# A change to a kernel

A Trainium2 kernel in raw Bass. Each change is traced through the code before it is run; then its result is given, and at the end why.

## The inputs

From the reference program:

~~~python
kernel_name = 'mk_xattn_ffn_d1_seqx_r8_11b690'
~~~

The reference program's inputs, by name, type and shape:

~~~text
x: float32 [64, 128, 128]
ctx_1024: float32 [64, 77, 128]
L0_xattn_Wk: float32 [128, 128]
L0_xattn_Wv: float32 [128, 128]
L0_xattn_bv: float32 [128]
L0_xattn_Wq: float32 [128, 128]
L0_xattn_bq: float32 [128]
L0_xattn_Wo: float32 [128, 128]
L0_xattn_bo: float32 [128]
L0_ffn_w1s: float32 [128, 512]
L0_ffn_w2s: float32 [128, 512]
L0_ffn_w3s: float32 [512, 128]
L0_ffn_W1: float32 [8, 128, 512]
L0_ffn_W2: float32 [8, 128, 512]
L0_ffn_W3: float32 [8, 512, 128]
L0_ffn_Wg: float32 [128, 8]
~~~

## The kernel

This version passes the check below. Parts that the changes do not touch are left out, as marked.

~~~python
from collections import namedtuple
from contextlib import ExitStack
import numpy as np
import concourse.bass as bass
from concourse import mybir
F32 = mybir.dt.float32
F32R = mybir.dt.float32r
BF16 = mybir.dt.bfloat16
I32 = mybir.dt.int32
ALU = mybir.AluOpType
ACT = mybir.ActivationFunctionType
AX = mybir.AxisListType
P = 128
B, K, D = 64, 77, 128
G = 4
NG = B // G
E, F = 8, 512
NK = F // P
TOK = B * P
R = 2 * P
TILES = (TOK + E * (R - 1)) // R
ROW = 2 * D + 1
PAD_TILES = TOK // R + 1
LIST_TILES = E * PAD_TILES + 1
RING = 6
STAGES = 4
LATE = 4
EPS = 1e-5
SCALE = 1.0 / float(np.sqrt(np.float32(D)))
KC = K + E
VC = D + E
SC = K + 1
UP_BANKS = ((0, 4), (2, 3))
T_BANKS = (7, 1)
LAST_BANKS = (1, 5, 6, 7)
NOWHERE = 4 * TOK
QUOTA = (0,) * 2 + (4,) * 10 + (3,) * 4
HALVES = (2,) * 4 + (1,) * 8 + (0,) * 4
Step = namedtuple("Step", "n lap slot")
def step(h, off, ring):
    lap, slot = divmod(off, ring)
    return Step(h * ring + off, h + lap, slot)
def later_than(s, k):
    return not isinstance(s.n, int) or s.n >= k
def chunks(i):
    first = sum(QUOTA[:i])
    return range(first, first + QUOTA[i])
def halves(i):
    first = sum(HALVES[:i])
    return range(first, first + HALVES[i])
def is_late(g):
    return g >= NG - LATE
def xattn_moe(nc, x, ctx_t, keys_in, values_in, w1s, w2s, w3s, W1, W2, W3, out):
    x_v = x.rearrange("b p d -> p b d")
    out_v = out.rearrange("b p d -> p b d")
    out_rows = out.rearrange("b p d -> (b p) d")
    rows = nc.dram_tensor("token_rows", (LIST_TILES * R, ROW), F32).ap()
    with ExitStack() as stack:
        def sb(name, shape, dt=F32):
            return stack.enter_context(nc.sbuf_tensor(name, shape, dt))
        def sem(name):
            return stack.enter_context(nc.semaphore(name))
        bank = [stack.enter_context(nc.psum_tensor(f"bank{i}", [P, 512], F32)) for i in range(6)]
        xy = stack.enter_context(nc.psum_tensor("xy", [P, 1024], F32))
        bank += [xy[:, 0:512], xy[:, 512:1024]]
        w12 = sb("w12", [P, (E + 1) * 4 * F], F32R)
        w3 = sb("w3", [P, (E + 1) * NK * D])
        res = sb("res", [P, B, D])
        parts_s = sb("parts_s", [P, 4 * G * P], F32R)
        shi = [parts_s[:, i * G * P:(i + 1) * G * P] for i in (0, 1)]
# ... lines 71 to 94 left out
        spare = sb("spare", [1, E])
        iota_t = sb("iota_t", [1, TILES])
        te_f = sb("te_f", [1, TILES])
        to_f = sb("to_f", [1, TILES])
        te = sb("te", [1, TILES], I32)
        to = sb("to", [1, TILES], I32)
        with ExitStack() as early:
            def eb(name, shape, dt=F32):
                return early.enter_context(nc.sbuf_tensor(name, shape, dt))
            raw = [eb(f"raw{i}", [P, F]) for i in range(2)]
            cxT = [eb(f"cxT{i}", [P, G * K]) for i in range(2)]
            kT = eb("kT", [P, G * KC])
            pr = eb("pr", [P, G * SC])
            prT = eb("prT", [P, G * P])
            vb = eb("vb", [P, G * VC])
            fold_k = eb("fold_k", [P, P])
            fold_v = eb("fold_v", [P, VC])
            keys_s = eb("keys_s", [P, 2 * P + 2 + E])
            values_s = eb("values_s", [P, 2 * P + VC + 2 * SC])
            center = eb("center", [P, P])
            qsum = eb("qsum", [P, 1])
            qcol = eb("qcol", [P, 1])
            neghalf = eb("neghalf", [P, G])
            weight = eb("weight", [P, E])
            st1 = [eb(f"st1_{i}", [P, G, 3]) for i in range(2)]
            ve1 = [eb(f"ve1_{i}", [P, G]) for i in range(2)]
            rs1 = [eb(f"rs1_{i}", [P, G]) for i in range(2)]
            nt1 = [eb(f"nt1_{i}", [P, G]) for i in range(2)]
            nb1 = [eb(f"nb1_{i}", [P, G]) for i in range(2)]
            std1 = [eb(f"std1_{i}", [P, G]) for i in range(4)]
            st2 = [eb(f"st2_{i}", [P, G, 3]) for i in range(2)]
            ve2 = [eb(f"ve2_{i}", [P, G]) for i in range(2)]
            rs2 = [eb(f"rs2_{i}", [P, G]) for i in range(2)]
            nmx = eb("nmx", [P, G])
            rsm = [eb(f"rsm{i}", [P, G]) for i in range(2)]
            lgx = [eb(f"lgx{i}", [P, G, E]) for i in range(2)]
            lgw = eb("lgw", [P, G, E])
            lg = eb("lg", [P, G, E])
            best = eb("best", [P, G])
            is_best = eb("is_best", [P, G, E])
            win = eb("win", [P, G])
            warm = eb("warm", [P, 1])
            at_row = eb("at_row", [P, G, E])
            pos_f = eb("pos_f", [P, G])
            pos = [eb(f"pos{i}", [P, G], I32) for i in range(4)]
            stage = [eb(f"stage{i}", [P, G * ROW]) for i in range(STAGES)]
        w12_t = [sb(f"w12_t{i}", [P, 4 * F], F32R) for i in range(2)]
        ws_raw = sg[1][:, 0:2 * F]
        tcmp = xn[0][0:1, 0:TILES * E].rearrange("p (c e) -> p c e", e=E)
        tskip = xn[1][0:1, 0:TILES * E].rearrange("p (c e) -> p c e", e=E)
        spent = res[:, :, :].rearrange("p b d -> p (b d)")
        w3_t = [spent[:, i * F:(i + 1) * F] for i in range(2)]
        row_in = [spent[:, 2 * F + i * 2 * ROW:2 * F + (i + 1) * 2 * ROW].rearrange("p (j c) -> p j c", j=2)
                  for i in range(RING)]
        y_part = spent[:, 0:LATE * G * D]
        row_out = [t[:, i * R:(i + 1) * R] for t in row_buf for i in range(RING // 3)]
        ge = sge
        gg = [sg[1][:, i * NK * R:(i + 1) * NK * R] for i in range(2)]
        wk_s, wq_s = keys_s[:, 0:P], keys_s[:, P:2 * P]
        bcol, wg = keys_s[:, 2 * P:2 * P + 2], keys_s[:, 2 * P + 2:]
        wo_s, wv_s, woT = values_s[:, 0:P], values_s[:, P:2 * P], values_s[:, 2 * P:2 * P + VC]
        bv_pad, bo_pad = values_s[:, 2 * P + VC:2 * P + VC + SC], values_s[:, 2 * P + VC + SC:]
        names = """keys_loaded values_loaded wshared_loaded w3_loaded w3s_loaded
        pool_consts consts center_ready
        wgc_ps wgc_sb fold_k_ps qsum_ready qcol_ready fold_k_sb wog_ps wog_sb fold_v_ps fold_v_sb kconst_ready vconst_ready
        wsplit_hi wsplit_lo half_split half_hi
        stats1 ve1_ready rs1_ready nt1_ready nb1_ready std1_ready xn_ready xnT_ps xnT_sb kT_ps kT_sb v_ps v_sb
        scores_ps nmax_ready lgx_ready exp_done rsum_ready prT_ps prT_sb att_ps res_ready stats2 ve2_ready rstd2
        lg_step xy_read choice onehot ranks_ps ranks_read pos_summed pos_ready counted
        n2_ready n2T_ps hi_ready lo_ready gate_ps up_ps gelu_done inner_ready down_ps acc_ready
        id_staged zero_acc lists_full pads_ready tiles_ready padded
        xT_ps x_hi x_ready w12_copied w3_copied r_up_ps r_gelu r_inner r_down_ps r_out
        y_read_last y_read_first last_based first_based last_down last_out y_stored
        act_passed dve_passed pool_passed""".split()
        S = {n: sem(n) for n in names}
        T = namedtuple("Sems", names)(**S)
        x_loaded = [sem(f"x_loaded{i}") for i in range(2)]
        cx_loaded = [sem(f"cx_loaded{i}") for i in range(2)]
        raw_loaded = [sem(f"raw_loaded{i}") for i in range(2)]
        listed = [sem(f"listed{i}") for i in range(STAGES)]
        tile_loaded = [sem(f"tile_loaded{i}") for i in range(RING)]
        scattered = [sem(f"scattered{i}") for i in range(RING)]
        def b4(ap, w=D):
            return ap.rearrange("p (g d) -> p g d", g=G)
        def group(g):
            return slice(g * G, (g + 1) * G)
        def pair(g, q):
            return res[:, g * G + 2 * q:g * G + 2 * q + 2, :].rearrange("p b d -> p d b")
        def staged(g):
            return stage[g % STAGES][:, :].rearrange("p (g c) -> p g c", g=G)
        def laps(g, ring):
            return g // ring + 1
        def tile(h, off):
            return step(h, off, RING)
        def t_ahead(t, k):
            lap, slot = divmod(t.slot + k, RING)
            return Step(t.n + k, t.lap + lap, slot)
        def t_has(s, k):
            return s is None or 0 <= s + k < TILES
        first = RING + 2
        loops = (TILES - 2 - first) // RING
        def run_routed(eng, slot):
            for s in range(-1, first):
                slot(step(0, s, RING), s)
            with eng.Fori(0, loops) as h:
                for u in range(RING):
                    slot(tile(h, first + u), None)
            for s in range(first + loops * RING, TILES):
                slot(tile(0, s), s)
        def carry(eng, passed):
            eng.sem_inc(passed, 1)
        block = stack.enter_context(nc.Block())
        @block.sync
        def _(sp):
            def load_x(g):
                if g >= 2:
                    sp.wait_ge(T.stats1, g - 1)
                sp.dma_start(res[:, group(g), :], x_v[:, group(g), :]).then_inc(x_loaded[g % 2], 16)
            def load_ctx(g):
                if g >= 2:
                    sp.wait_ge(T.v_ps, g - 1)
                sp.dma_start(cxT[g % 2][:, :], ctx_t[:, g * G * K:(g + 1) * G * K]).then_inc(cx_loaded[g % 2], 16)
            def load_half(n):
                if n >= 2:
                    sp.wait_ge(T.half_split, n - 1)
                src = (W1, W2)[n % 2]
                sp.dma_start(raw[n % 2][:, :], src[n // 2, :, :]).then_inc(raw_loaded[n % 2], 16)
            load_x(0)
            load_ctx(0)
            load_x(1)
            load_ctx(1)
            for dst, src in ((0, w1s), (1, w2s)):
                sp.dma_start(ws_raw[:, dst * F:(dst + 1) * F], src).then_inc(T.wshared_loaded, 16)
            sp.dma_start(w3[:, E * NK * D:].rearrange("p (s d) -> p s d", d=D),
                         w3s.rearrange("(k p) d -> p k d", p=P)).then_inc(T.w3s_loaded, 16)
            for i in range(NG):
                if i + 2 < NG:
                    load_x(i + 2)
                    load_ctx(i + 2)
                for n in halves(i):
                    load_half(n)
            sp.dma_start(w3[:, 0:E * NK * D].rearrange("p (s d) -> p s d", d=D),
                         W3.rearrange("e (k p) d -> p (e k) d", p=P)).then_inc(T.w3_loaded, 16)
            def pad(row):
                sp.dma_start(rows[bass.ds(row, R), :].rearrange("(j p) c -> p j c", j=2),
                             padding[:, :].unsqueeze(1).to_broadcast([P, 2, ROW])).then_inc(T.padded, 16)
            pad(E * PAD_TILES * R)
            sp.wait_ge(T.pads_ready, 1)
            for e in range(E):
                pad(sp.value_load(pad_i[0:1, e:e + 1], min_val=0, max_val=(LIST_TILES - 1) * R))
            def load_tile(t, first=False):
                row = sp.value_load(to[0:1, bass.ds(t.n, 1)], min_val=0, max_val=(LIST_TILES - 1) * R)
                if first:
                    sp.wait_ge(T.padded, (E + 1) * 16)
                    for r in range(STAGES):
                        sp.wait_ge(listed[r], G * 16 * (NG // STAGES))
                if later_than(t, RING):
                    sp.wait_ge(scattered[t.slot], 32 * t.lap)
                sp.dma_start(row_in[t.slot], rows[bass.ds(row, R), :].rearrange("(j p) c -> p j c", j=2)
                             ).then_inc(tile_loaded[t.slot], 16)
            sp.wait_ge(T.tiles_ready, 1)
            for k in range(RING):
                load_tile(tile(0, k), first=k == 0)
            with sp.Fori(1, TILES // RING) as h:
                for u in range(RING):
                    load_tile(tile(h, u))
            for k in range(TILES // RING * RING, TILES):
                load_tile(tile(0, k))
            for r in range(RING):
                sp.wait_ge(scattered[r], 32 * ((TILES - r + RING - 1) // RING))
            cut = (LATE - 1) * G * D
            first, last = slice((NG - LATE) * G, (NG - 1) * G), slice((NG - 1) * G, NG * G)
            sp.dma_start(y_part[:, cut:].rearrange("p (b d) -> p b d", d=D), out_v[:, last, :]).then_inc(T.y_read_last, 16)
            sp.dma_start(y_part[:, 0:cut].rearrange("p (b d) -> p b d", d=D), out_v[:, first, :]).then_inc(T.y_read_first, 16)
            sp.wait_ge(T.first_based, 1)
            sp.dma_start(out_v[:, first, :], y_part[:, 0:cut].rearrange("p (b d) -> p b d", d=D)
                         ).then_inc(T.y_stored, 16)
            def store(j, n):
                at = cut + j * D
                sp.wait_ge(T.last_out, j + n)
                sp.dma_start(out_v[:, (NG - 1) * G + j:(NG - 1) * G + j + n, :],
                             y_part[:, at:at + n * D].rearrange("p (b d) -> p b d", d=D)).then_inc(T.y_stored, 16)
            store(0, 2)
            store(3, 1)
            sp.wait_ge(T.y_stored, 4 * 16)
        @block.gpsimd
        def _(pool):
            def const(ins):
                ins.then_inc(T.pool_consts, 1)
            const(nc.gpsimd.memset(ident, 0.0))
            const(nc.gpsimd.memset(center[:, :], -1.0 / P))
            const(nc.gpsimd.memset(ones_b[:, :], 1.0))
            const(nc.gpsimd.memset(neghalf[:, :], -0.5))
            const(nc.gpsimd.memset(ones_f[:, :], 1.0))
            for g in range(G):
                const(nc.gpsimd.iota(start_b[:, g, :], [[PAD_TILES * R // P, E]], base=0, channel_multiplier=0,
                                     allow_small_or_imprecise_dtypes=True))
            pool.wait_ge(T.pool_consts, 9)
            nc.gpsimd.affine_select(out=center[:, :], in_=center[:, :], compare_op=ALU.not_equal, fill=1.0 - 1.0 / P,
                                    base=0, pattern=[[-1, P]], channel_multiplier=1).then_inc(T.center_ready, 1)
            nc.gpsimd.affine_select(out=ident, in_=ident, compare_op=ALU.not_equal, fill=1.0, base=0,
                                    pattern=[[-1, P]], channel_multiplier=1).then_inc(T.consts, 1)
            def rstd1(g):
                pool.wait_ge(T.stats1, g + 1)
                nc.gpsimd.tensor_scalar(ve1[g % 2][:, :], st1[g % 2][:, :, 2], 1.0 / D, EPS, ALU.mult, ALU.add
                                        ).then_inc(T.ve1_ready, 1)
                pool.wait_ge(T.ve1_ready, g + 1)
                nc.gpsimd.tensor_tensor(rs1[g % 2][:, :], ve1[g % 2][:, :], neghalf[:, :], ALU.pow
                                        ).then_inc(T.rs1_ready, 1)
                pool.wait_ge(T.rs1_ready, g + 1)
                nc.gpsimd.tensor_tensor(nt1[g % 2][:, :], st1[g % 2][:, :, 1], rs1[g % 2][:, :], ALU.mult
                                        ).then_inc(T.nt1_ready, 1)
                nc.gpsimd.tensor_tensor(std1[g % 4][:, :], ve1[g % 2][:, :], rs1[g % 2][:, :], ALU.mult
                                        ).then_inc(T.std1_ready, 1)
                pool.wait_ge(T.nt1_ready, g + 1)
                nc.gpsimd.tensor_scalar(nb1[g % 2][:, :], nt1[g % 2][:, :], -1.0, 1.0, ALU.mult, ALU.add
                                        ).then_inc(T.nb1_ready, 1)
            def norm1(g):
                pool.wait_ge(T.nb1_ready, g + 1)
                if g >= 2:
                    pool.wait_ge(T.xnT_ps, g - 1)
                for j in range(G):
                    last = nc.gpsimd.tensor_scalar(b4(xn[g % 2][:, :])[:, j, :], res[:, g * G + j, :],
                                                   rs1[g % 2][:, j:j + 1], nb1[g % 2][:, j:j + 1], ALU.mult, ALU.add)
                last.then_inc(T.xn_ready, 1)
            rstd1(0)
            norm1(0)
            nc.gpsimd.affine_select(out=tri[:, :], in_=ones_b[:, :], compare_op=ALU.is_gt, fill=0.0, base=0,
                                    pattern=[[1, P]], channel_multiplier=-1).then_inc(T.consts, 1)
            nc.gpsimd.affine_select(out=rest[:, :], in_=ones_b[:, :], compare_op=ALU.is_ge, fill=0.0, base=0,
                                    pattern=[[-1, P]], channel_multiplier=1).then_inc(T.consts, 1)
            const(nc.gpsimd.memset(padding[:, 0:2 * D], 0.0))
            const(nc.gpsimd.memset(padding[:, 2 * D:ROW].bitcast(I32), NOWHERE))
            const(nc.gpsimd.iota(weight[:, :], [[-1, E]], base=E, channel_multiplier=0,
                                 allow_small_or_imprecise_dtypes=True))
            const(nc.gpsimd.iota(start_e[:, :], [[PAD_TILES * R, E]], base=0, channel_multiplier=0,
                                 allow_small_or_imprecise_dtypes=True))
            const(nc.gpsimd.iota(iota_t[:, :], [[1, TILES]], base=0, channel_multiplier=0,
                                 allow_small_or_imprecise_dtypes=True))
            const(nc.gpsimd.iota(numbers[:, :], [[P, B]], base=0, channel_multiplier=1))
            rstd1(1)
            norm1(1)
            def split(n):
                base = n // 2 * 4 * F + n % 2 * 2 * F
                hi = w12[:, base:base + F]
                pool.wait_ge(raw_loaded[n % 2], 16 * laps(n, 2))
                nc.gpsimd.tensor_copy(hi, raw[n % 2][:, :]).then_inc(T.half_hi, 1)
                pool.wait_ge(T.half_hi, n + 1)
                nc.gpsimd.tensor_tensor(w12[:, base + F:base + 2 * F], raw[n % 2][:, :], hi.bitcast(F32), ALU.subtract
                                        ).then_inc(T.half_split, 1)
            def rstd2(g):
                pool.wait_ge(T.stats2, g + 1)
                nc.gpsimd.tensor_scalar(ve2[g % 2][:, :], st2[g % 2][:, :, 2], 1.0 / D, EPS, ALU.mult, ALU.add
                                        ).then_inc(T.ve2_ready, 1)
                pool.wait_ge(T.ve2_ready, g + 1)
                nc.gpsimd.tensor_tensor(rs2[g % 2][:, :], ve2[g % 2][:, :], neghalf[:, :], ALU.pow
                                        ).then_inc(T.rstd2, 1)
            def number_rows(g):
                if g >= STAGES:
                    pool.wait_ge(listed[g % STAGES], G * 16 * laps(g - STAGES, STAGES))
                nc.gpsimd.tensor_copy(staged(g).bitcast(I32)[:, :, 2 * D], numbers[:, group(g)]
                                      ).then_inc(T.id_staged, 1)
                if is_late(g):
                    nc.gpsimd.memset(staged(g)[:, :, 0:D], 0.0).then_inc(T.zero_acc, 1)
            def to_lists(g):
                pool.wait_ge(T.id_staged, g + 1)
                if is_late(g):
                    pool.wait_ge(T.zero_acc, g - (NG - LATE) + 1)
                else:
                    pool.wait_ge(T.acc_ready, g + 1)
                pool.wait_ge(T.pos_ready, g + 1)
                pool.wait_ge(T.n2_ready, g + 1)
                for j in range(G):
                    nc.gpsimd.indirect_dma_start(
                        rows, bass.IndirectOffsetOnAxis(ap=pos[g % 4][:, j:j + 1], axis=0),
                        stage[g % STAGES][:, j * ROW:(j + 1) * ROW], None, bounds_check=E * PAD_TILES * R - 1,
                        oob_is_err=False).then_inc(listed[g % STAGES], 16)
            for i in range(NG):
                if i >= 4:
                    to_lists(i - 4)
                if i >= 1:
                    rstd2(i - 1)
                if i >= 2 and is_late(i - 2):
                    to_lists(i - 2)
                for n in halves(i)[0:1]:
                    split(n)
                if i + 2 < NG:
                    rstd1(i + 2)
                    norm1(i + 2)
                if i >= 1:
                    number_rows(i - 1)
                for n in halves(i)[1:]:
                    split(n)
            to_lists(NG - 2)
            rstd2(NG - 1)
            number_rows(NG - 1)
            to_lists(NG - 1)
            def slot(t, s):
                if t_has(s, 0):
                    for j in range(2):
                        pool.wait_ge(T.r_out, 2 * t.n + j + 1)
                        carry(pool, T.pool_passed)
                        nc.gpsimd.indirect_dma_start(
                            out_rows, bass.IndirectOffsetOnAxis(ap=row_in[t.slot][:, j, 2 * D:ROW].bitcast(I32), axis=0),
                            row_out[t.slot][:, j * D:(j + 1) * D], None, bounds_check=TOK - 1, oob_is_err=False
                        ).then_inc(scattered[t.slot], 16)
            run_routed(pool, slot)
        @block.scalar
        def _(act):
            act.dma_start(keys_s[:, :], keys_in).then_inc(T.keys_loaded, 16)
            act.dma_start(values_s[:, :], values_in).then_inc(T.values_loaded, 16)
            act.wait_ge(T.wgc_sb, 1)
            nc.scalar.copy(kT[:, :].rearrange("p (g c) -> p g c", g=G)[:, :, K:KC],
                           wgc.unsqueeze(1).to_broadcast([P, G, E])).then_inc(T.kconst_ready, 1)
            act.wait_ge(T.wog_ps, 1)
            nc.scalar.copy(woT[:, P:VC], bank[3][:, 256:256 + E]).then_inc(T.wog_sb, 1)
            act.wait_ge(T.fold_v_ps, 1)
            nc.scalar.copy(fold_v[:, :], bank[4][:, 0:VC]).then_inc(T.fold_v_sb, 1)
            def evac_keys(g):
                act.wait_ge(T.kT_ps, g + 1)
                if g >= 1:
                    act.wait_ge(T.scores_ps, g)
                nc.scalar.copy(kT[:, :].rearrange("p (g c) -> p g c", g=G)[:, :, 0:K],
                               xy[:, 0:G * K].rearrange("p (g c) -> p g c", g=G)).then_inc(T.kT_sb, 1)
            def evac_x(g):
                act.wait_ge(T.xnT_ps, g + 1)
                if g >= 1:
                    act.wait_ge(T.scores_ps, g)
                nc.scalar.copy(xnT[:, :], bank[0][:, :]).then_inc(T.xnT_sb, 1)
            def evac_values(g):
                act.wait_ge(T.v_ps, g + 1)
                if g >= 1:
                    act.wait_ge(T.att_ps, g)
                nc.scalar.copy(vb[0:K, :].rearrange("p (h c) -> p h c", h=2),
                               xy[0:K, :].rearrange("p (h c) -> p h c", h=2)[:, :, 0:2 * VC]).then_inc(T.v_sb, 1)
            def gelu(n):
                act.wait_ge(T.gate_ps, n + 1)
                if n >= 2:
                    act.wait_ge(T.inner_ready, n - 1)
                nc.scalar.activation(sge[n % 2][:, :], bank[2][:, :], ACT.Gelu).then_inc(T.gelu_done, 1)
            def exponentials(g):
                act.wait_ge(T.nmax_ready, g + 1)
                act.wait_ge(T.lgx_ready, g + 1)
                if g >= 1:
                    act.wait_ge(T.prT_ps, g)
                    act.wait_ge(T.xy_read, g)
                for j in range(G):
                    last = nc.scalar.activation(pr[:, j * SC:j * SC + K], bank[4][:, j * KC:j * KC + K],
                                                ACT.Exp, bias=nmx[:, j:j + 1], scale=1.0,
                                                accum_out=pr[:, j * SC + K:j * SC + SC])
                last.then_inc(T.exp_done, 1)
            def evac_hi(g):
                act.wait_ge(T.n2T_ps, g + 1)
                if g >= 2:
                    act.wait_ge(T.up_ps, NK * (g - 1))
                nc.scalar.copy(shi[g % 2], bank[7]).then_inc(T.hi_ready, 1)
            def evac_probs(g):
                act.wait_ge(T.prT_ps, g + 1)
                if g >= 1:
                    act.wait_ge(T.att_ps, g)
                nc.scalar.copy(prT[0:SC, :], bank[4][0:SC, :]).then_inc(T.prT_sb, 1)
            for i in range(NG):
                a = i - 1
                evac_keys(i)
                evac_x(i)
                for n in chunks(i)[0:2]:
                    gelu(n)
                evac_values(i)
                for n in chunks(i)[2:3]:
                    gelu(n)
                nc.scalar.activation(warm[:, :], ones_f[:, :], ACT.Exp)
                exponentials(i)
                if a >= 0:
                    evac_hi(a)
                evac_probs(i)
                for n in chunks(i)[3:]:
                    gelu(n)
# ... lines 472 to 476 left out
            def copy_w12(t, w, e):
                if w == 0 and later_than(t, 2):
                    act.wait_ge(T.r_up_ps, 2 * (t.n - 1))
                    carry(act, T.act_passed)
                nc.scalar.copy(w12_t[t.slot % 2][:, w * 2 * F:(w + 1) * 2 * F],
                               w12[:, bass.ds(e * (4 * F) + w * 2 * F, 2 * F)].bitcast(F32)
                               ).then_inc(T.w12_copied, 1)
            def r_gelu(t, half):
                act.wait_ge(T.r_up_ps, 2 * t.n + half + 1)
                if later_than(t, 1):
                    act.wait_ge(T.r_inner, 2 * t.n - 1 + half)
                nc.scalar.activation(ge[half][:, :], bank[UP_BANKS[half][0]][:, :], ACT.Gelu).then_inc(T.r_gelu, 1)
            def load_expert(t):
                return act.value_load(te[0:1, bass.ds(t.n, 1)], min_val=0, max_val=E - 1)
            def slot(t, s):
                if t_has(s, 2):
                    f = t_ahead(t, 2)
                    e = load_expert(f)
                for half in range(2):
                    if t_has(s, 2):
                        copy_w12(f, half, e)
                    if t_has(s, 1):
                        r_gelu(t_ahead(t, 1), half)
# ... lines 500 to 511 left out
            run_routed(act, slot)
            act.wait_ge(T.r_inner, 2 * TILES)
            for k in range(NK):
                gelu(NK * (NG - 1) + k)
            act.wait_ge(T.last_out, 3)
            at = ((LATE - 1) * G + 2) * D
            act.dma_start(out_v[:, (NG - 1) * G + 2, :], y_part[:, at:at + D]).then_inc(T.y_stored, 16)
        @block.vector
        def _(dve):
            def stats1(g):
                dve.wait_ge(x_loaded[g % 2], 16 * laps(g, 2))
                if g >= 2:
                    dve.wait_ge(T.nt1_ready, g - 1)
                for q in range(2):
                    last = nc.vector.bn_stats(st1[g % 2][:, 2 * q:2 * q + 2, :].rearrange("p b c -> p (b c)"), pair(g, q))
                last.then_inc(T.stats1, 1)
            def residual(g):
                dve.wait_ge(T.att_ps, g + 1)
                dve.wait_ge(T.rsum_ready, g + 1)
                for j in range(G):
                    at = j // 2 * 512 + j % 2 * VC
                    last = nc.vector.scalar_tensor_tensor(res[:, g * G + j, :], xy[:, at:at + D], rsm[g % 2][:, j:j + 1],
                                                          res[:, g * G + j, :], ALU.mult, ALU.add)
                last.then_inc(T.res_ready, 1)
            def att_logits(g):
# ... lines 537 to 543 left out
                nc.vector.tensor_tensor(lg[:, :, :].rearrange("p (h j) e -> p h j e", h=2),
                                        lgw[:, :, :].rearrange("p (h j) e -> p h j e", h=2), at_x, ALU.add
                                        ).then_inc(T.lg_step, 1)
                dve.wait_ge(T.lg_step, 2 * g + 2)
                dve.sem_inc(T.xy_read, 1)
            def stats2(g):
                dve.wait_ge(T.res_ready, g + 1)
                if g >= 2:
                    dve.wait_ge(T.rstd2, g - 1)
                for q in range(2):
                    last = nc.vector.bn_stats(st2[g % 2][:, 2 * q:2 * q + 2, :].rearrange("p b c -> p (b c)"), pair(g, q))
                last.then_inc(T.stats2, 1)
            def choose_best(g):
                nc.vector.reduce_max(best[:, :], lg[:, :, :], AX.X).then_inc(T.choice, 1)
# ... lines 558 to 573 left out
            def norm2(g):
                dve.wait_ge(T.rstd2, g + 1)
                if g >= STAGES:
                    dve.wait_ge(listed[g % STAGES], G * 16 * laps(g - STAGES, STAGES))
                for j in range(G):
                    last = nc.vector.tensor_scalar(staged(g)[:, j, D:2 * D], res[:, g * G + j, :], st2[g % 2][:, j, 1:2],
                                                   rs2[g % 2][:, j:j + 1], ALU.subtract, ALU.mult)
                last.then_inc(T.n2_ready, 1)
            def maxima(g):
                dve.wait_ge(T.scores_ps, g + 1)
                sc = bank[4][:, 0:G * KC].rearrange("p (g c) -> p g c", g=G)
                nc.vector.tensor_reduce(nmx[:, :], sc[:, :, 0:K], AX.X, ALU.max, negate=True).then_inc(T.nmax_ready, 1)
                dve.wait_ge(T.std1_ready, g + 1)
                nc.vector.tensor_tensor(lgx[g % 2][:, :, :], sc[:, :, K:KC],
                                        std1[g % 4][:, :].unsqueeze(2).to_broadcast([P, G, E]), ALU.mult
                                        ).then_inc(T.lgx_ready, 1)
            def reciprocals(g):
                dve.wait_ge(T.exp_done, g + 1)
                nc.vector.reciprocal(rsm[g % 2][:, :], pr[:, :].rearrange("p (g c) -> p g c", g=G)[:, :, K]
                                     ).then_inc(T.rsum_ready, 1)
            def positions(g):
                dve.wait_ge(T.ranks_ps, g + 1)
                nc.vector.tensor_tensor(at_row[:, :, :], bank[5][:, 0:G * E].rearrange("p (g e) -> p g e", g=G),
                                        oh[g % 2][:, :, :], ALU.mult).then_inc(T.ranks_read, 1)
                dve.wait_ge(T.ranks_read, g + 1)
                nc.vector.tensor_reduce(pos_f[:, :], at_row[:, :, :], AX.X, ALU.add).then_inc(T.pos_summed, 1)
                dve.wait_ge(T.pos_summed, g + 1)
                nc.vector.tensor_copy(pos[g % 4][:, :], pos_f[:, :]).then_inc(T.pos_ready, 1)
            def low(g):
                dve.wait_ge(T.hi_ready, g + 1)
                nc.vector.tensor_tensor(slo[g % 2], bank[7], shi[g % 2].bitcast(F32), ALU.subtract
                                        ).then_inc(T.lo_ready, 1)
            def inner(n, slot=None):
                s, k = divmod(n, NK)
                dve.wait_ge(T.gelu_done, n + 1)
                dve.wait_ge(T.up_ps, n + 1)
                if k == 0 and 2 <= s < NG - 1:
                    dve.wait_ge(T.down_ps, s - 1)
                into = sg[s % 2 if slot is None else slot]
                nc.vector.tensor_tensor(into[:, k * 512:(k + 1) * 512], sge[n % 2][:, :], bank[3][:, :], ALU.mult
                                        ).then_inc(T.inner_ready, 1)
            def accumulate(g):
                dve.wait_ge(T.down_ps, g + 1)
                into = res[:, group(g), :] if is_late(g) else staged(g)[:, :, 0:D]
                nc.vector.tensor_tensor(into, res[:, group(g), :], b4(bank[1][:, :]), ALU.add).then_inc(T.acc_ready, 1)
            stats1(0)
            dve.wait_ge(T.fold_k_ps, 1)
            nc.vector.tensor_reduce(qsum[:, :], bank[2][:, 0:P], AX.X, ALU.add).then_inc(T.qsum_ready, 1)
            dve.wait_ge(T.qsum_ready, 1)
            nc.vector.tensor_scalar(qcol[:, :], qsum[:, :], bank[2][:, P:P + 1], -1.0 / D, ALU.subtract, ALU.mult
                                    ).then_inc(T.qcol_ready, 1)
            dve.wait_ge(T.qcol_ready, 1)
            nc.vector.tensor_scalar(fold_k[:, :], bank[2][:, 0:P], qcol[:, :], SCALE, ALU.add, ALU.mult
                                    ).then_inc(T.fold_k_sb, 1)
            dve.wait_ge(T.wgc_ps, 1)
# ... lines 629 to 643 left out
            for i in range(NG):
# ... lines 645 to 665 left out
                if a >= 0:
                    low(a)
                if 0 <= d < NG - LATE:
                    accumulate(d)
                for n in chunks(i)[3:]:
# ... lines 671 to 682 left out
            def link(ins):
                links[0] += 1
                ins.then_inc(T.choice, 1)
                dve.wait_ge(T.choice, links[0])
# ... lines 687 to 691 left out
            link(nc.vector.tensor_tensor(cnt[:, :], ranks, start_e[0:1, :], ALU.subtract))
            link(nc.vector.tensor_scalar(cnt_i[:, :], cnt[:, :], float(R - 1), None, ALU.add))
            link(nc.vector.tensor_single_scalar(cnt_i[:, :], cnt_i[:, :], int(np.log2(R)), ALU.arith_shift_right))
            link(nc.vector.tensor_copy(cnt[:, :], cnt_i[:, :]))
            accumulate(NG - 4)
            inner(NK * (NG - 3) + 3)
            low(end)
            link(nc.vector.tensor_tensor_scan(tend[:, :], ones_f[0:1, :].to_broadcast([1, E]), cnt[:, :], 0.0,
                                              ALU.mult, ALU.add))
            link(nc.vector.tensor_scalar(spare[:, :], cnt[:, :], -1.0, float(PAD_TILES), ALU.mult, ALU.add))
            link(nc.vector.tensor_tensor(tcmp, iota_t[:, :].unsqueeze(2).to_broadcast([1, TILES, E]),
                                         tend[:, :].unsqueeze(1).to_broadcast([1, TILES, E]), ALU.is_ge))
            inner(NK * (NG - 2))
            link(nc.vector.tensor_tensor(tskip, tcmp, spare[:, :].unsqueeze(1).to_broadcast([1, TILES, E]), ALU.mult))
            link(nc.vector.tensor_reduce(to_f[:, :], tskip, AX.X, ALU.add))
            link(nc.vector.tensor_tensor(to_f[:, :], to_f[:, :], iota_t[:, :], ALU.add))
            link(nc.vector.tensor_scalar(to[:, :], to_f[:, :], float(E * PAD_TILES), float(R), ALU.min, ALU.mult))
            link(nc.vector.tensor_reduce(te_f[:, :], tcmp, AX.X, ALU.add))
            link(nc.vector.tensor_scalar(te[:, :], te_f[:, :], float(E - 1), None, ALU.min))
            dve.sem_inc(T.tiles_ready, 1)
            inner(NK * (NG - 2) + 1)
            accumulate(NG - 3)
            inner(NK * (NG - 2) + 2)
            inner(NK * (NG - 2) + 3)
            def copy_w3(t):
                e = dve.value_load(te[0:1, bass.ds(t.n, 1)], min_val=0, max_val=E - 1)
                if later_than(t, 2):
                    dve.wait_ge(T.r_down_ps, 2 * (t.n - 1))
                    carry(dve, T.dve_passed)
                nc.vector.tensor_copy(w3_t[t.slot % 2], w3[:, bass.ds(e * F, F)]).then_inc(T.w3_copied, 1)
            def r_inner(t, half):
                dve.wait_ge(T.r_gelu, 2 * t.n + half + 1)
                if half == 0 and later_than(t, 2):
                    dve.wait_ge(T.r_down_ps, 2 * (t.n - 1))
                nc.vector.tensor_tensor(gg[t.slot % 2][:, half * F:(half + 1) * F], ge[half][:, :],
                                        bank[UP_BANKS[half][1]][:, :], ALU.mult).then_inc(T.r_inner, 1)
            def r_out(t, j):
                dve.wait_ge(T.r_down_ps, 2 * t.n + j + 1)
                if j == 0 and later_than(t, RING):
                    dve.wait_ge(scattered[t.slot], 32 * t.lap)
                nc.vector.tensor_tensor(row_out[t.slot][:, j * D:(j + 1) * D], row_in[t.slot][:, j, 0:D],
                                        bank[5 + j][:, 0:D], ALU.add).then_inc(T.r_out, 1)
            def parts(t):
                dve.wait_ge(T.xT_ps, t.n + 1)
                if later_than(t, 2):
                    dve.wait_ge(T.r_up_ps, 2 * (t.n - 1))
                src = bank[T_BANKS[t.slot % 2]][:, 0:R]
                nc.vector.tensor_copy(xh[t.slot % 2][:, :], src).then_inc(T.x_hi, 1)
                dve.wait_ge(T.x_hi, t.n + 1)
                nc.vector.tensor_tensor(xl[t.slot % 2][:, :], src, xh[t.slot % 2][:, :].bitcast(F32), ALU.subtract
                                        ).then_inc(T.x_ready, 1)
            def slot(t, s):
                if t_has(s, 2):
                    parts(t_ahead(t, 2))
                if t_has(s, 1):
                    copy_w3(t_ahead(t, 1))
                for half in range(2):
                    if t_has(s, 1):
                        r_inner(t_ahead(t, 1), half)
                    if t_has(s, 0):
                        r_out(t, half)
            dve.wait_ge(T.w3_loaded, 16)
            parts(tile(0, 0))
            accumulate(NG - 2)
            run_routed(dve, slot)
            for k in range(NK):
                inner(NK * end + k, slot=0)
            late = (NG - LATE) * G
            flat = res[:, late:NG * G, :].rearrange("p b d -> p (b d)")
            cut = (LATE - 1) * G * D
            dve.wait_ge(T.y_read_last, 16)
            nc.vector.tensor_tensor(y_part[:, cut:], y_part[:, cut:], flat[:, cut:], ALU.add).then_inc(T.last_based, 1)
            dve.wait_ge(T.y_read_first, 16)
            nc.vector.tensor_tensor(y_part[:, 0:cut], y_part[:, 0:cut], flat[:, 0:cut], ALU.add
                                    ).then_inc(T.first_based, 1)
            dve.wait_ge(T.last_based, 1)
            for j in range(G):
                dve.wait_ge(T.last_down, j + 1)
                at = cut + j * D
                nc.vector.tensor_tensor(y_part[:, at:at + D], y_part[:, at:at + D], bank[LAST_BANKS[j]][:, 0:D],
                                        ALU.add).then_inc(T.last_out, 1)
        @block.tensor
        def _(pe):
            mm, tr = nc.tensor.matmul, nc.tensor.transpose
            pe.wait_ge(T.keys_loaded, 16)
            mm(bank[2][:, 0:P], wk_s, wq_s, start=True, stop=True)
            mm(bank[2][:, P:P + 2], wk_s, bcol, start=True, stop=True).then_inc(T.fold_k_ps, 1)
            pe.wait_ge(T.center_ready, 1)
            mm(bank[3][:, 0:E], center[:, :], wg, start=True, stop=True).then_inc(T.wgc_ps, 1)
            pe.wait_ge(T.values_loaded, 16)
            pe.wait_ge(T.wgc_sb, 1)
            mm(bank[3][:, 256:256 + E], wo_s, wgc, start=True, stop=True).then_inc(T.wog_ps, 1)
            def transpose_in(g):
                pe.wait_ge(T.xn_ready, g + 1)
                if g >= 1:
                    pe.wait_ge(T.xnT_sb, g)
                for j in range(G):
                    last = tr(bank[0][:, j * P:(j + 1) * P], b4(xn[g % 2][:, :])[:, j, :], ident)
                last.then_inc(T.xnT_ps, 1)
            def keys(g):
                pe.wait_ge(cx_loaded[g % 2], 16 * laps(g, 2))
                if g >= 1:
                    pe.wait_ge(T.v_sb, g)
                mm(xy[:, 0:G * K], fold_k[:, :], cxT[g % 2][:, :], start=True, stop=True).then_inc(T.kT_ps, 1)
            def values(g):
                pe.wait_ge(T.kT_sb, g + 1)
                if g >= 1:
                    pe.wait_ge(T.xy_read, g)
                    pe.wait_ge(T.res_ready, g)
                if g >= 2:
                    pe.wait_ge(T.lo_ready, g - 1)
                for j in range(G):
                    at = j // 2 * 512 + j % 2 * VC
                    last = mm(xy[0:K, at:at + VC], cxT[g % 2][:, j * K:(j + 1) * K], fold_v[:, :], start=True, stop=True)
                last.then_inc(T.v_ps, 1)
            def scores(g):
                pe.wait_ge(T.xnT_sb, g + 1)
                pe.wait_ge(T.kT_sb, g + 1)
                if g >= 1:
                    pe.wait_ge(T.prT_sb, g)
                for j in range(G):
                    last = mm(bank[4][:, j * KC:(j + 1) * KC], xnT[:, j * P:(j + 1) * P],
                              kT[:, j * KC:(j + 1) * KC], start=True, stop=True)
                last.then_inc(T.scores_ps, 1)
            def transpose_probs(g):
                pe.wait_ge(T.exp_done, g + 1)
                pe.wait_ge(T.lgx_ready, g + 1)
                for j in range(G):
                    last = tr(bank[4][0:SC, j * P:(j + 1) * P], pr[:, j * SC:(j + 1) * SC], ident)
                last.then_inc(T.prT_ps, 1)
            def attend(g):
                pe.wait_ge(T.prT_sb, g + 1)
                pe.wait_ge(T.v_sb, g + 1)
                if g + 1 < NG:
                    pe.wait_ge(T.kT_sb, g + 2)
                if g >= 1:
                    pe.wait_ge(T.lo_ready, g)
                for j in range(G):
                    at = j // 2 * 512 + j % 2 * VC
                    last = mm(xy[:, at:at + VC], prT[0:SC, j * P:(j + 1) * P], vb[0:SC, j * VC:(j + 1) * VC],
                              start=True, stop=True)
                last.then_inc(T.att_ps, 1)
            def transpose_n2(g):
                pe.wait_ge(T.n2_ready, g + 1)
                if g + 1 < NG:
                    pe.wait_ge(T.v_sb, g + 2)
                for j in range(G):
                    last = tr(bank[7][:, j * P:(j + 1) * P], staged(g)[:, j, D:2 * D], ident)
                last.then_inc(T.n2T_ps, 1)
# ... lines 841 to 856 left out
            def down(g, half):
                if half == 0:
                    pe.wait_ge(T.inner_ready, NK * (g + 1))
                    if g >= 1:
                        pe.wait_ge(T.acc_ready, g)
                for j in range(2 * half, 2 * half + 2):
                    for k in range(NK):
                        last = mm(bank[1][:, j * D:(j + 1) * D], sg[g % 2][:, k * 512 + j * P:k * 512 + (j + 1) * P],
                                  w3[:, (E * NK + k) * D:(E * NK + k + 1) * D], start=k == 0, stop=k == NK - 1)
                if half:
                    last.then_inc(T.down_ps, 1)
            def count(first, batches, lhsT, rhs):
                return mm(bank[5][:, first * E:(first + batches) * E], lhsT, rhs,
                          start=False, stop=True, skip_group_check=True)
            def rank(g):
                pe.wait_ge(T.onehot, g + 1)
                all_oh = oh[g % 2][:, :, :].rearrange("p g e -> p (g e)")
                last = count(0, G, tri[:, :], all_oh)
                for j in range(G - 1):
                    last = count(j + 1, G - 1 - j, ones_b[:, :],
                                 oh[g % 2][:, j:j + 1, :].to_broadcast([P, G - 1 - j, E]))
                last.then_inc(T.ranks_ps, 1)
            def finish_count(g):
                pe.wait_ge(T.ranks_read, g + 1)
                all_oh = oh[g % 2][:, :, :].rearrange("p g e -> p (g e)")
                last = count(0, G, rest[:, :], all_oh)
                for j in range(1, G):
                    last = count(0, j, ones_b[:, :], oh[g % 2][:, j:j + 1, :].to_broadcast([P, j, E]))
                last.then_inc(T.counted, 1)
# ... lines 886 to 899 left out
            for i in range(NG):
                a, d = i - 1, i - 3
                down_now = 0 <= d < NG - LATE
                for n in chunks(i)[0:1]:
                    up(n)
# ... lines 905 to 945 left out
            def fetch_T(t):
                pe.wait_ge(tile_loaded[t.slot], 16 * (t.lap + 1))
                for j in range(2):
                    last = tr(bank[T_BANKS[t.slot % 2]][:, j * P:(j + 1) * P], row_in[t.slot][:, j, D:2 * D], ident)
                last.then_inc(T.xT_ps, 1)
# ... lines 951 to 965 left out
            def r_down(t, j):
                if j == 0:
                    pe.wait_ge(T.r_inner, 2 * (t.n + 1))
                    pe.wait_ge(T.w3_copied, t.n + 1)
                if later_than(t, 1):
                    pe.wait_ge(T.r_out, 2 * t.n - 1 + j)
                for k in range(NK):
                    last = mm(bank[5 + j][:, 0:D], gg[t.slot % 2][:, k * R + j * P:k * R + (j + 1) * P],
                              w3_t[t.slot % 2][:, k * D:(k + 1) * D], start=k == 0, stop=k == NK - 1)
                last.then_inc(T.r_down_ps, 1)
            def slot(t, s):
                if s == -1:
                    pe.wait_ge(T.x_ready, 1)
                    r_up(t_ahead(t, 1), 0)
                    pe.wait_ge(T.acc_ready, NG - 1)
                    fetch_T(t_ahead(t, 2))
                    r_up(t_ahead(t, 1), 1)
# ... lines 983 to 999 left out
            pe.wait_ge(T.inner_ready, NK * NG - 1)
            pe.wait_ge(T.r_out, 2 * TILES)
            for j in range(G):
                for k in range(NK - 1):
# ... lines 1004 to 1007 left out
            for j in range(G):
                mm(bank[LAST_BANKS[j]][:, 0:D], sg[0][:, k * 512 + j * P:k * 512 + (j + 1) * P],
                   w3[:, (E * NK + k) * D:(E * NK + k + 1) * D], start=False, stop=True).then_inc(T.last_down, 1)
_INS = ['x', 'ctx_t', 'keys_in', 'values_in', 'L0_ffn_w1s', 'L0_ffn_w2s', 'L0_ffn_w3s', 'L0_ffn_W1', 'L0_ffn_W2', 'L0_ffn_W3']
def kernel(**inputs):
# ... lines 1013 to 1025 left out
    for name in _INS:
        a = np.ascontiguousarray(laid[name])
        arrays[name] = a
        args.append(nc.dram_tensor(name, a.shape, mybir.dt.from_np(a.dtype), kind="ExternalInput").ap())
    args.append(nc.dram_tensor("y", (B, P, D), F32, kind="ExternalOutput").ap())
# ... lines 1031 to 1034 left out
~~~

## The check

Each version is built for the chip and then run in the instruction-level simulator with its race detector on. The run must end, and the outputs must be finite and agree with the reference within bounds. A version can fail by a data race, a semaphore race, a deadlock, NaN or inf, wrong values, a read of memory that it has not written, or a refusal by the build. The simulator fills memory that was never written with NaN and refuses most reads of bytes that still belong to an earlier tile. The race detector takes semaphore waits and drains, with what follows from them, as order. Queue order serves between TensorE's matmuls and transposes, except in the row-tile case below; on another engine it does not order a compute instruction's write after an earlier compute instruction's read, whatever the distance. It also counts as data races, when nothing orders them, two engines on one PSUM bank and 32-partition quadrant, reads included; two matmuls from different row tiles of one tiling mode into one bank and quadrant; and two Pool instructions in which different Q7 cores both read or both write the same 16 partitions, the cores being counted from each operand's start partition. A wait on an engine's compute instruction covers its earlier compute instructions. Most reads of SBUF or PSUM bytes last written under another tensor's name are refused, padding included.

## Change 1, to the kernel above

~~~diff
--- before.py
+++ after.py
@@ -164,7 +164,7 @@
         n2_ready n2T_ps hi_ready lo_ready gate_ps up_ps gelu_done inner_ready down_ps acc_ready
         id_staged zero_acc lists_full pads_ready tiles_ready padded
         xT_ps x_hi x_ready w12_copied w3_copied r_up_ps r_gelu r_inner r_down_ps r_out
-        y_read_last y_read_first last_based first_based last_down last_out y_stored
+        y_read_last last_based last_down last_out y_stored
         act_passed dve_passed pool_passed""".split()
         S = {n: sem(n) for n in names}
         T = namedtuple("Sems", names)(**S)
@@ -263,12 +263,9 @@
             for r in range(RING):
                 sp.wait_ge(scattered[r], 32 * ((TILES - r + RING - 1) // RING))
             cut = (LATE - 1) * G * D
-            first, last = slice((NG - LATE) * G, (NG - 1) * G), slice((NG - 1) * G, NG * G)
-            sp.dma_start(y_part[:, cut:].rearrange("p (b d) -> p b d", d=D), out_v[:, last, :]).then_inc(T.y_read_last, 16)
-            sp.dma_start(y_part[:, 0:cut].rearrange("p (b d) -> p b d", d=D), out_v[:, first, :]).then_inc(T.y_read_first, 16)
-            sp.wait_ge(T.first_based, 1)
-            sp.dma_start(out_v[:, first, :], y_part[:, 0:cut].rearrange("p (b d) -> p b d", d=D)
-                         ).then_inc(T.y_stored, 16)
+            last = slice((NG - 1) * G, NG * G)
+            sp.dma_start(y_part[:, cut:].rearrange("p (b d) -> p b d", d=D), out_v[:, last, :]
+                         ).then_inc(T.y_read_last, 16)
             def store(j, n):
                 at = cut + j * D
                 sp.wait_ge(T.last_out, j + n)
@@ -276,7 +273,7 @@
                              y_part[:, at:at + n * D].rearrange("p (b d) -> p b d", d=D)).then_inc(T.y_stored, 16)
             store(0, 2)
             store(3, 1)
-            sp.wait_ge(T.y_stored, 4 * 16)
+            sp.wait_ge(T.y_stored, (LATE + 2) * 16)
         @block.gpsimd
         def _(pool):
             def const(ins):
@@ -399,6 +396,12 @@
                             row_out[t.slot][:, j * D:(j + 1) * D], None, bounds_check=TOK - 1, oob_is_err=False
                         ).then_inc(scattered[t.slot], 16)
             run_routed(pool, slot)
+            for r in range(RING):
+                pool.wait_ge(scattered[r], 32 * ((TILES - r + RING - 1) // RING))
+            pool.wait_ge(T.acc_ready, NG - 1)
+            for g in range(NG - LATE, NG - 1):
+                nc.gpsimd.dma_start(out_v[:, group(g), :], res[:, group(g), :], accum_op=ALU.add
+                                    ).then_inc(T.y_stored, 16)
         @block.scalar
         def _(act):
             act.dma_start(keys_s[:, :], keys_in).then_inc(T.keys_loaded, 16)
@@ -761,9 +764,6 @@
             cut = (LATE - 1) * G * D
             dve.wait_ge(T.y_read_last, 16)
             nc.vector.tensor_tensor(y_part[:, cut:], y_part[:, cut:], flat[:, cut:], ALU.add).then_inc(T.last_based, 1)
-            dve.wait_ge(T.y_read_first, 16)
-            nc.vector.tensor_tensor(y_part[:, 0:cut], y_part[:, 0:cut], flat[:, 0:cut], ALU.add
-                                    ).then_inc(T.first_based, 1)
             dve.wait_ge(T.last_based, 1)
             for j in range(G):
                 dve.wait_ge(T.last_down, j + 1)
~~~

### Trace

1. The diff, in order.
   - Semaphores: `y_read_first` and `first_based` go.
   - SP tail: the load of `out` groups 12 to 14 into `y_part[:, 0:cut]`, the wait on `first_based` and the store back go. The load of group 15 into `y_part[:, cut:]` stays.
   - SP end: the `y_stored` wait becomes `(LATE + 2) * 16`.
   - Pool: after `run_routed`, waits on the six `scattered` and on `acc_ready`, then three accumulating DMAs from `res` into `out_v`, each adding 16 to `y_stored`.
   - DVE: the `y_read_first` wait and the add into `y_part[:, 0:cut]` go.

2. Leftover names. In the printed lines neither removed semaphore is used any more. In SP, local `first` goes; `load_tile` has its own parameter `first`, and `first=k == 0` is a keyword, so nothing reads a missing local. DVE still defines `cut`, `late` and `flat` before the group 15 add. Two semaphores fewer cost no space.

3. `y_stored` by hand. Increments: Pool, g = 12, 13, 14, gives 48; `store(0, 2)` gives 16; `store(3, 1)` gives 16; ScalarE's store of batch j = 2 gives 16. The total is 96, and `(4 + 2) * 16` is 96. Could a partial total meet the wait? The full sum is needed, so every one of the six DMAs must have finished. No other engine waits on it. Neither a hang nor an ambiguous wait arises.

4. The `scattered` waits. TILES = (8192 + 8·255) // 256 = 10232 // 256 = 39. Each tile makes two scatters of 16, which is 32. Slot 0 holds tiles 0, 6, ..., 36: seven, and (39 - 0 + 5) // 6 = 7, value 224. Slot 2 holds 2, ..., 38: seven, and 42 // 6 = 7. Slot 3 holds 3, ..., 33: six, and 41 // 6 = 6, value 192. Slot 5: 39 // 6 = 6, tiles 5 to 35. The issue count agrees: `run_routed` goes -1..7, then loops (39 - 2 - 8) // 6 = 4 of six, tiles 8 to 31, then 32 to 38. Each wait equals its semaphore's final value, so all scatters have landed. The Trainium skill's DMA page says that an accumulating DMA reads its destination and writes it later, and that another write between is lost unless the earlier DMA's semaphore is waited on; these waits do precisely that against the scatters.

5. Who wrote the `out` bytes being added to? Every token of groups 12 to 14 goes through `to_lists`, with the accumulator part zeroed by `is_late` in `number_rows`. Its row is then scattered as `row_in[:, j, 0:D]` (zero) plus the expert result. Padding rows carry NOWHERE = 32768, above TOK - 1 = 8191, and are skipped. So `out` holds the routed part once, and adding `res` gives the sum that DVE formed before.

6. Who wrote the `res` bytes? `accumulate(g)` with `is_late(g)` writes `res[:, group(g), :]` for g = 12, 13, 14, through `accumulate(NG - 4)`, `(NG - 3)`, `(NG - 2)`. `acc_ready` counts 12 in the loop for d = 0 to 11, then 13, 14, 15. Pool waits for NG - 1 = 15, thus for `accumulate(14)`, and a wait on an engine's compute instruction covers its earlier compute instructions. Group 15 has no accumulate, so 15 is also reachable, before DVE enters `run_routed`.

7. Is the late part of `res` overwritten as scratch? Columns of groups 12 to 14 are 48·128 = 6144 to 7679. The aliases: `w3_t` 0 to 1023; `row_in` 1024 to 1024 + 6·514 = 4108; `y_part` 0 to 2047. None reaches 6144. The tensor name stays `res` for all, since `spent` is a view. DVE's later read of `flat[:, cut:]` covers 7680 to 8191, a different group and only a read.

8. DRAM overlap between the queues at the end. `out` is (b p d), so group g is four whole batches. Pool touches batches 48 to 59; SP loads 60 to 63 and stores 60, 61, 63; ScalarE stores 62. The three accumulating DMAs cover 48 to 51, 52 to 55 and 56 to 59. No pair shares bytes, so the lack of waits among them is harmless.

9. Does the removed block carry other order? `sp.wait_ge(T.first_based, 1)` held back the group 15 stores, but those have `sp.wait_ge(T.last_out, j + n)`. DVE's chain keeps `y_read_last`, then `last_based`, then `last_down`. The group 15 load writes columns 1536 to 2047, over `row_in` slots 0 and 1. SP's own six `scattered` waits still precede it, and each scatter follows `r_out`, which follows the transpose of that tile through `r_up` and `r_down`. Some of `r_up` and `slot` are partly left out, but the load and its waits are as they were.

10. Operand legality. The DMA has both sides [128, 4, 128] fp32; the source takes partitions from dim 0, the last dim is contiguous in 512-byte runs. The skill's DMA page puts per-element accumulate on SWDGE from GpSimd only, which is the issuing engine here. No cast and no PSUM is involved. Each destination element is named once. There are 512 runs per DMA over 16 engines, far below any stated count, and 128 elements per run is under the 2048 of the inline adder.

11. Cycle check. Pool waits on its own finished scatters and on an early DVE count; SP waits on Pool and on `last_out`; DVE and PE tails wait on neither Pool's new DMAs nor `y_stored`. PE's tail needs `r_out` and `inner_ready` only as far as printed. No loop forms.

12. Weighing. The riskiest new access is the accumulating read-modify-write of `out` batches 48 to 59 against the scatters; the six `pool.wait_ge(scattered[r], ...)` lines close it, and `pool.wait_ge(T.acc_ready, NG - 1)` closes the source. Counts, bytes and values all agree, so the forecast is a pass, with a small remainder for how the builder takes an accumulating DMA into DRAM.

Verdict before the run: it passes the check (chance of passing: 90 in 100).

### Result

The version failed with a semaphore race.

~~~text
SemaphoreRace: SP (I-538) increments semaphore 188:y_stored from 48 to 64 and is not ordered after Pool (I-7361)'s wait for it >= 48, which can be met by Pool (I-1496) (incremented it to 16), Pool (I-1497) (incremented it to 32), Pool (I-1498) (incremented it to 48) and also by Pool (I-1497) (incremented it to 32), Pool (I-1498) (incremented it to 48) and this update: on hardware the wait may pass after either.
~~~

## Trying a fix

The message sets SP's increment of `y_stored` from 48 to 64 against a Pool wait for at least 48, I-7361. No printed Pool line waits on `y_stored`, so that wait is likely one the build adds to let Pool's own DMAs finish. Pool's three accumulating DMAs, I-1496 to I-1498, give 3·16 = 48. The change's `.then_inc(T.y_stored, 16)` on them put them on the semaphore that SP's stores also raise. Nothing orders an SP store after Pool's wait or after all three Pool DMAs, so it can replace I-1496's 16 and let the wait pass early. ScalarE's store shares this slip. Pool's DMAs need a semaphore of their own, as with `scattered`. Ordering every other store behind Pool would tie together disjoint batches. SP must then wait for both totals.

~~~diff
--- before.py
+++ after.py
@@ -165,5 +165,5 @@
         id_staged zero_acc lists_full pads_ready tiles_ready padded
         xT_ps x_hi x_ready w12_copied w3_copied r_up_ps r_gelu r_inner r_down_ps r_out
-        y_read_last last_based last_down last_out y_stored
+        y_read_last last_based last_down last_out y_stored y_added
         act_passed dve_passed pool_passed""".split()
         S = {n: sem(n) for n in names}
@@ -274,5 +274,6 @@
             store(0, 2)
             store(3, 1)
-            sp.wait_ge(T.y_stored, (LATE + 2) * 16)
+            sp.wait_ge(T.y_stored, 3 * 16)
+            sp.wait_ge(T.y_added, (LATE - 1) * 16)
         @block.gpsimd
         def _(pool):
@@ -402,5 +403,5 @@
             for g in range(NG - LATE, NG - 1):
                 nc.gpsimd.dma_start(out_v[:, group(g), :], res[:, group(g), :], accum_op=ALU.add
-                                    ).then_inc(T.y_stored, 16)
+                                    ).then_inc(T.y_added, 16)
         @block.scalar
         def _(act):
~~~

Only Pool's three DMAs raise `y_added`, so a wait for 48 needs all of them, whoever makes it. `y_stored` keeps two SP stores and one ScalarE store, again 48, and only SP waits for that total. The semaphore count is still one below the original kernel's. The remaining risk is a data race or a wrong sum in the accumulating DMAs that the first message hid, but the `scattered` and `acc_ready` waits cover both sides, so a pass is likely. Chance of passing: 88 in 100.

The patched version passed the check.

The run confirms that giving Pool's three DMAs `y_added` removes the race; the patched version was not run on a chip. The patch cures the fault: no foreign increment can meet a count of `y_added`, and SP still waits for all six DMAs. It gives up no part of the change and adds no order between stores, only one semaphore. Where Pool's wait comes from stays an inference, since no printed line shows it. The hunks were not tested apart.

## Why change 1 failed

The rule comes from the message: an increment may not stand in for one that a wait counts, unless it is ordered after the wait or after the counted increments. The full total at SP was safe; a wait for a partial total was not. Before the change Pool added nothing to `y_stored`, so no total of its own existed there.

Harm on a chip is unclear: the early pass is possible there, but SP still waited for the full 96, and what follows Pool's wait is not printed.

The trace in hindsight. Step 3 went wrong: "No other engine waits on it. Neither a hang nor an ambiguous wait arises." It tested only SP's wait for the total 96, which is indeed unambiguous, and assumed that the printed waits were all the waits. Step 11 repeats this by listing Pool's waits without one on `y_stored`.

The printed code showed the warning sign: `y_stored` became the only semaphore incremented by DMAs from Pool and from other queues. Pool's other DMA semaphores, `listed` and `scattered`, take increments from Pool alone. The Trainium skill's DMA page advises dedicating one semaphore to a DMA, which pointed at the same place; the patched version does so for Pool's group of three.

The recounts that bear on the result hold: the scatter totals and the tile count of step 4, the 96 of step 3, the `acc_ready` value of step 6 and the columns of step 7.

To carry over. When a change lets a further queue or engine increment a semaphore, as Pool's DMAs did here, check every wait for less than the full total, including one that is absent from the source. Each increment that could stand in for one that such a wait counts must be ordered after the wait or after the increments that it counts. A final wait for the full sum clears only itself.
